# A change to a kernel

A Trainium2 kernel in raw Bass. Each change is traced through the code before it is run; then its result is given, and at the end why.

## The inputs

The reference program's inputs, by name, type and shape:

~~~text
x: float32 [1, 512, 512]
ctx_1024: float32 [1, 8192, 512]
L0_xattn_Wq: float32 [512, 512]
L0_xattn_bq: float32 [512]
L0_xattn_Wk: float32 [512, 512]
L0_xattn_bk: float32 [512]
L0_xattn_Wv: float32 [512, 512]
L0_xattn_bv: float32 [512]
L0_xattn_Wo: float32 [512, 512]
L0_xattn_bo: float32 [512]
L0_attn_W_qkv: float32 [512, 1536]
L0_attn_qn_w: float32 [512]
L0_attn_kn_w: float32 [512]
L0_attn_W_out: float32 [512, 512]
L0_attn_b_out: float32 [512]
L0_ffn_Wr: float32 [512, 8]
L0_ffn_router_bias: float32 [8]
L0_ffn_Wg: float32 [4, 512, 256]
L0_ffn_Wu: float32 [4, 512, 256]
L0_ffn_Wd: float32 [4, 256, 512]
L0_ffn_conv_w: float32 [4, 1, 512]
L0_ffn_conv_b: float32 [512]
~~~

## The kernel

This version passes the check below. Parts that the changes do not touch are left out, as marked.

~~~python
from contextlib import ExitStack
import concourse.bass as bass
from concourse import mybir
ALU = mybir.AluOpType
ACT = mybir.ActivationFunctionType
AX = mybir.AxisListType
F32 = mybir.dt.float32
F32R = mybir.dt.float32r
P = 128
D = 512
C = D // P
T = 512
TT = T // P
KEYS = 8192
PK = 2 * P
# ... lines 16 to 21 stand in the diff
PB = 4
CNB = 3
HALF = T // 2
# ... lines 25 to 28 left out
TOP_EPS = 1e-9
DH = 32
HG = P // DH
# ... lines 32 to 39 stand in the diff
SUB_LEAD = 8
PAIRED = ((NSB - 1) * SB - 2, NSB * SB - 2)
E = 8
# ... lines 43 to 60 left out
NROWS = 3 * D + E
def perceiver_block(nc, x, ctx_t, ctx_n, wq_t, wk_in, wv_in, wo_t, wqkv_in, wout_in, pieces, cols_in, rows_in, out):
    with ExitStack() as stack:
        def sb(name, shape, dt=F32, on=stack):
            return on.enter_context(nc.sbuf_tensor(name, shape, dt))
        def sem(name):
            return stack.enter_context(nc.semaphore(name))
        bank = stack.enter_context(nc.psum_tensor("bank", [P, 8, 512], F32))
        ident = sb("ident", [P, P])
# ... lines 70 to 78 left out
        ones = sb("ones", [P, 1])
# ... lines 80 to 89 left out
        def at(kib, name, shape, dt=F32):
            size = 4
            for n in shape[1:]:
                size *= n
            assert kib * 1024 + size <= ARENA * 1024
            return nc.alloc_sbuf_tensor_at(name, shape, dt, offset=base + int(kib * 1024))
# ... lines 96 to 100 left out
        xT = parts(0, "xT", [P, C, T])
# ... lines 102 to 109 left out
        qT = parts(112, "qT", [P, C, T])
        qb = at(164, "qb", [P, C, T])
# ... lines 112 to 115 left out
        qk = parts(144, "qk", [P, C, T])
        raw_t = [at(48 + 4 * b, f"raw_t{b}", [P, C, PK]) for b in range(2)]
        raw_n = [at(56 + 4 * b, f"raw_n{b}", [P, 2, D]) for b in range(2)]
        ct = [parts(128 + 8 * b, f"ct{b}", [P, C, PK]) for b in range(2)]
        cn = [parts((112, 120, 160)[b], f"cn{b}", [P, 2, D]) for b in range(CNB)]
# ... lines 121 to 127 stand in the diff
        acc = xn
# ... lines 129 to 137 stand in the diff
        w2 = {"k": parts(16, "w2_k", [P, C, D]), "out": parts(144, "w2_out", [P, C, D]),
              "q": parts(96, "w2_q", [P, C, D]), "v": parts(112, "w2_v", [P, C, D])}
        w2_raw = {"k": at(24, "w2_k_raw", [P, C, D]), "out": at(152, "w2_out_raw", [P, C, D]),
                  "q": at(104, "w2_q_raw", [P, C, D]), "v": at(56, "w2_v_raw", [P, C, D])}
        wout = w2["out"]
        square = at(48, "square", [P, D])
        qs = at(64, "qs", [P, TT, D])
# ... lines 145 to 151 stand in the diff
        late = at(94, "late", [P, 512])
        def late_stat(a, *dims):
# ... lines 154 to 176 left out
        order = {(kind, e): n for n, (kind, e) in enumerate(PIECES)}
        xf = at(160, "xf", [P, C, PAD + T])
        score_rows = at(168.25, "score_rows", [2 * E, T])
# ... lines 180 to 223 left out
        ones_ready = sem("ones_ready")
# ... lines 225 to 239 left out
        qb_step = sem("qb_step")
        wr_high = sem("wr_high")
        wr_ready = sem("wr_ready")
# ... lines 243 to 249 stand in the diff
        cnh_ready = sem("cnh_ready")
        cnl_ready = sem("cnl_ready")
# ... lines 252 to 260 stand in the diff
        sub_done = sem("sub_done")
        ph_ready = sem("ph_ready")
# ... lines 263 to 268 left out
        acc_scaled = sem("acc_scaled")
# ... lines 270 to 283 left out
        v_ready = sem("v_ready")
        qn_row_loaded = sem("qn_row_loaded")
# ... lines 286 to 290 left out
        qn_ready = sem("qn_ready")
        kv_psum = sem("kv_psum")
        kvf_ready = sem("kvf_ready")
        kvh_ready = sem("kvh_ready")
# ... lines 295 to 321 left out
        def wait(eng, s, n):
            if isinstance(n, int) and n <= 0:
                return
            eng.wait_ge(s, n)
# ... lines 326 to 329 left out
        def _(sp):
            def load_weights(e):
                sp.dma_start(wv_raw[:, e, :], wv_in[e]).then_inc(wv_loaded[e], 16)
                sp.dma_start(wo_raw[:, e, :], wo_t[e]).then_inc(wo_loaded[e], 16)
            def load_x(t):
                sp.dma_start(xs[:, t, :], x[t]).then_inc(x_loaded[t], 16)
# ... lines 336 to 343 left out
            for e in range(C):
                sp.dma_start(wq_raw[:, e, :], wq_t[e]).then_inc(wq_loaded[e], 16)
            sp.dma_start(cols[:], cols_in).then_inc(cols_loaded, 16)
            sp.dma_start(wk_raw[:], wk_in).then_inc(wk_loaded, 16)
            for b in range(2):
                sp.dma_start(raw_t[b][:], ctx_t[b]).then_inc(rawt_loaded[b], 16)
            sp.dma_start(rows[:], rows_in[0:NROWS].partition_broadcast(P)).then_inc(rows_loaded, 16)
            for b in range(2):
                sp.dma_start(raw_n[b][:], ctx_n[b]).then_inc(rawn_loaded[b], 16)
            for p in range(2, NP + AHEAD // 2):
                if p < NP:
                    sp.wait_ge(ctl_ready, p - 1)
                    sp.dma_start(raw_t[p % 2][:], ctx_t[p]).then_inc(rawt_loaded[p % 2], 16)
# ... lines 357 to 363 stand in the diff
                n = p - AHEAD // 2 + 2
                if 2 <= n < NP:
                    sp.wait_ge(cnl_ready, n - 1)
                    sp.dma_start(raw_n[n % 2][:], ctx_n[n]).then_inc(rawn_loaded[n % 2], 16)
            sp.wait_ge(cnl_ready, NP)
            sp.dma_start(w2_raw["v"][:], wqkv_in[2]).then_inc(w2_loaded["v"], 16)
# ... lines 370 to 375 stand in the diff
                sp.wait_ge(piece_ready, n - 1)
                sp.dma_start(piece_raw[n % 2][:], pieces[n]).then_inc(piece_loaded[n % 2], 16)
            for t in range(TT):
                sp.wait_ge(out_ready, t + 1)
                sp.dma_start(out[t], xs[:, t, :]).then_inc(out_stored, 16)
            sp.wait_ge(out_stored, 16 * TT)
        @block.gpsimd
        def _(pool):
            pool.memset(ident[:], 0.0).then_inc(ident_ready, 1)
            pool.wait_ge(ident_ready, 1)
            pool.affine_select(out=ident[:], in_=ident[:], compare_op=ALU.not_equal, fill=1.0, base=0,
                               pattern=[[-1, P]], channel_multiplier=1).then_inc(ident_ready, 1)
            def split_wo(e):
# ... lines 389 to 391 left out
                pool.tensor_tensor(wo[1][:, e, :], wo_raw[:, e, :], wo[0][:, e, :].bitcast(F32), ALU.subtract).then_inc(wo_ready, 1)
            pool.memset(ones[:], 1.0).then_inc(ones_ready, 1)
            for e in range(1, C):
                split_wo(e)
            for e in range(C):
                pool.wait_ge(wq_high, e + 1)
                pool.tensor_tensor(wq[1][:, e, :], wq_raw[:, e, :], wq[0][:, e, :].bitcast(F32), ALU.subtract).then_inc(wq_ready, 1)
            pool.wait_ge(wk_high, 1)
            pool.tensor_tensor(wk[1][:], wk_raw[:], wk[0][:].bitcast(F32), ALU.subtract).then_inc(wk_ready, 1)
# ... lines 401 to 405 left out
            pool.tensor_tensor(wr[:, :, 1, :], wr_raw, wr[:, :, 0, :].bitcast(F32), ALU.subtract).then_inc(wr_ready, 1)
            pool.wait_ge(wv_ready, C)
            pool.wait_ge(ctl_ready, 2)
            for e in range(C):
# ... lines 410 to 414 left out
                pool.tensor_scalar(dst[:], wo_raw[:, e, :], col("bv", e), None, ALU.mult).then_inc(bv_step, 1)
# ... lines 416 to 434 left out
            def low_w2(name, h):
                part = slice(2 * h, 2 * h + 2)
                pool.wait_ge(w2_high, 2 * W2_ORDER.index(name) + h + 1)
                pool.tensor_tensor(w2[name][1][:, part, :], w2_raw[name][:, part, :], w2[name][0][:, part, :].bitcast(F32),
                                   ALU.subtract).then_inc(w2_ready, 1)
            def split_k2(h):
# ... lines 441 to 444 left out
                pool.tensor_tensor(w2["k"][1][:, part, :], w2_raw["k"][:, part, :], w2["k"][0][:, part, :].bitcast(F32),
                                   ALU.subtract).then_inc(k2_ready, 1)
            for p in range(NP):
                pool.wait_ge(cnh_ready, p + 1)
                pool.tensor_tensor(cn[p % CNB][1][:], raw_n[p % 2][:], cn[p % CNB][0][:].bitcast(F32),
                                   ALU.subtract).then_inc(cnl_ready, 1)
                if p in K2_SPLIT:
                    split_k2(K2_SPLIT[p])
                if 3 <= p % (SB // 2) < 3 + C and p > SB // 2:
                    n, c = p // (SB // 2), p % (SB // 2) - 3
                    pool.wait_ge(alpha_ready, n)
                    pool.wait_ge(acc_added, (n - 1) * C + c + 1)
                    pool.tensor_tensor(acc[:, c, :], acc[:, c, :], alpha_b[:], ALU.mult).then_inc(acc_scaled, 1)
# ... lines 458 to 461 left out
            def split_piece(n):
                pool.wait_ge(piece_loaded[n % 2], 16 * (n // 2 + 1))
                pool.tensor_copy(piece[n][0][:], piece_raw[n % 2][:]).then_inc(piece_high, 1)
                pool.wait_ge(piece_high, n + 1)
                pool.tensor_tensor(piece[n][1][:], piece_raw[n % 2][:], piece[n][0][:].bitcast(F32),
                                   ALU.subtract).then_inc(piece_ready, 1)
            pool.wait_ge(k_ready, 2)
            pool.tensor_tensor(k_sum[:], ks[:, 0, :], ks[:, 1, :], ALU.add).then_inc(k_sum_step, 1)
            split_piece(0)
            for t in range(2, TT):
# ... lines 472 to 483 stand in the diff
            pool.wait_ge(z_psum, TT)
            pool.memset(xf[:, :, 0:PAD], 0.0).then_inc(pads_ready, 1)
            for n in range(10, 12):
                split_piece(n)
# ... lines 488 to 491 left out
        S_BANKS = (4, 5)
        MISC = 7
# ... lines 494 to 496 left out
        X1_BANKS = (6, 7, 0, 1)
        KQV_BANKS = (4, 5, 2, 3, 6, 7)
        KSUM_BANK = 0
        QN_BANKS = (1, 4, 5, 0)
        KV_BANKS = (2, 3, 6, 7)
# ... lines 502 to 508 left out
        def _(act):
# ... lines 510 to 513 left out
            def high_xT(n, banks):
                t = n % TT
                act.wait_ge(xnT_psum, n + 1 if n < TT else n + 1 - TT)
                act.copy(xT[0][:, :, t * P:(t + 1) * P],
                         bank[:, banks[t], :].rearrange("p (c t) -> p c t", c=C)).then_inc(xh_ready, 1)
# ... lines 519 to 554 left out
            act.copy(wk[0][:], wk_raw[:]).then_inc(wk_high, 1)
            def high_ct(p):
                act.wait_ge(rawt_loaded[p % 2], 16 * (p // 2 + 1))
                wait(act, s_done, 2 * p - 2)
                act.copy(ct[p % 2][0][:], raw_t[p % 2][:]).then_inc(cth_ready, 1)
            def high_cn(p):
# ... lines 561 to 563 left out
                if p == 0:
                    act.wait_ge(init_done, 1)
                act.copy(cn[p % CNB][0][:], raw_n[p % 2][:]).then_inc(cnh_ready, 1)
# ... lines 567 to 573 left out
            for c in range(C):
                act.copy(wvo[0][:, c, :], bank[:, WVO_BANKS[c], :]).then_inc(wvoh_ready, 1)
            for c in range(C):
                act.wait_ge(qk_psum, c + 1)
                act.copy(qk[0][:, c, :], bank[:, Q_BANKS[c], :]).then_inc(qkh_ready, 1)
            def keep(i):
                act.wait_ge(s_done, i + 1)
                act.copy(ring[:, i % RING, :], bank[:, S_BANKS[i % 2], :]).then_inc(kept, 1)
            def exponents(q):
                act.wait_ge(sub_done, q + 1)
                if q >= PB:
                    act.wait_ge(pv_done, products_of(q - PB))
                act.activation(ph[q % PB][:], ring[:, q % RING, :], ACT.Exp, scale=SCALE).then_inc(ph_ready, 1)
                wait(act, den_done, q if p_bank(q) == p_bank(q - 1) else q - 1)
# ... lines 588 to 597 stand in the diff
            def high_w2(name, h):
                part = slice(2 * h, 2 * h + 2)
                act.wait_ge(w2_loaded[name], 16)
                act.copy(w2[name][0][:, part, :], w2_raw[name][:, part, :]).then_inc(w2_high, 1)
            for s in range(TILES + AHEAD):
                k = s - AHEAD
                if s % 2 == 0 and 2 <= s // 2 + 1 < NP:
                    high_ct(s // 2 + 1)
                if s % SB == 4 and s > 2 * SB and s // SB <= NSB:
# ... lines 607 to 614 stand in the diff
                    high_cn(k // 2 + 2)
                if k in W2_HIGH:
                    high_w2(*W2_HIGH[k])
            for c in range(C):
                act.wait_ge(acc_added, (NSB - 1) * C + c + 1)
# ... lines 620 to 630 stand in the diff
                wait(act, q_ssq, n)
                s = int(kind == "q")
                act.activation(square[:], bank[:, KQV_BANKS[PROJECTIONS.index((kind, t)) % 6], :], ACT.Square,
                               accum_out=ssq[:, t, s:s + 1]).then_inc(q_ssq, 1)
            def root(kind, t):
                s = int(kind == "q")
                act.wait_ge(ms_ready, SQUARES.index((kind, t)) + 1)
                act.activation(rms[:, t, s:s + 1], rms[:, t, s:s + 1], ACT.Sqrt).then_inc(rms_ready, 1)
            def copy_v(t):
                act.wait_ge(v2_psum, t + 1)
# ... lines 641 to 655 stand in the diff
            for kind, t in SQUARES[2:]:
# ... lines 657 to 673 stand in the diff
                act.wait_ge(xl_ready, 4 * TT + t + 1)
                act.copy(xf[:, :, PAD + t * P:PAD + (t + 1) * P],
# ... lines 676 to 680 left out
            high_xT(4 * TT, X2_BANKS)
            std_of(2 * TT + 2)
            high_xT(4 * TT + 1, X2_BANKS)
            apply_of(2 * TT + 2)
            high_xT(4 * TT + 2, X2_BANKS)
            std_of(2 * TT + 3)
            apply_of(2 * TT + 3)
            high_xT(4 * TT + 3, X2_BANKS)
            for t in range(TT):
                whole_xT(t)
            def high_hid(m):
                act.wait_ge(hid_full_ready, m + 1)
                wait(act, down_psum, (m - 2) * TT)
                act.copy(hid[m % 3][0][:], hid_full[m % 2][:]).then_inc(hidh_ready, 1)
            for m in range(M):
                act.wait_ge(g_psum, m + 1)
                wait(act, hid_full_ready, m - 1)
# ... lines 698 to 700 left out
                if m == 1:
                    act.wait_ge(route_psum, 1)
                    act.copy(score_rows[:], bank[0:2 * E, 4, :]).then_inc(rows_ready, 1)
                    act.wait_ge(route_step, 1)
                    act.activation(sig[:], logits[:], ACT.Sigmoid).then_inc(sig_ready, 1)
                if 2 <= m < 2 + TT:
                    t = m - 2
                    act.wait_ge(cw_ready, 1)
                    wait(act, xs_added, 2 * (t - 1))
# ... lines 710 to 712 left out
        def _(dve):
# ... lines 714 to 729 left out
            def low_xT(n, banks):
                t = n % TT
                dve.wait_ge(xh_ready, n + 1)
                dve.tensor_tensor(xT[1][:, :, t * P:(t + 1) * P],
                                  bank[:, banks[t], :].rearrange("p (c t) -> p c t", c=C),
                                  xT[0][:, :, t * P:(t + 1) * P].bitcast(F32), ALU.subtract).then_inc(xl_ready, 1)
# ... lines 736 to 756 left out
            low_xT(1, XT_BANKS)
            low_xT(2, XT_BANKS)
            low_xT(3, XT_BANKS)
            def low_ct(p):
                dve.wait_ge(cth_ready, p + 1)
                dve.tensor_tensor(ct[p % 2][1][:], raw_t[p % 2][:], ct[p % 2][0][:].bitcast(F32),
                                  ALU.subtract).then_inc(ctl_ready, 1)
            dve.wait_ge(cols_loaded, 16)
            for c in range(C):
                dve.wait_ge(qTh_ready, c + 1)
                dve.scalar_tensor_tensor(out=qT[1][:, c, :], in0=bank[:, Q_BANKS[c], :], scalar=col("bq", c),
                                         in1=qT[0][:, c, :].bitcast(F32), op0=ALU.add, op1=ALU.subtract).then_inc(qTl_ready, 1)
                dve.tensor_scalar(qb[:, c, :], bank[:, Q_BANKS[c], :], col("bq", c), col("bk", c), ALU.add,
                                  ALU.mult).then_inc(qb_step, 1)
            for c in range(C):
                dve.wait_ge(wvoh_ready, c + 1)
                dve.tensor_tensor(wvo[1][:, c, :], bank[:, WVO_BANKS[c], :], wvo[0][:, c, :].bitcast(F32),
                                  ALU.subtract).then_inc(wvol_ready, 1)
            for n in range(2):
                low_ct(n)
            for c in range(C):
                dve.wait_ge(qkh_ready, c + 1)
                dve.tensor_tensor(qk[1][:, c, :], bank[:, Q_BANKS[c], :], qk[0][:, c, :].bitcast(F32),
                                  ALU.subtract).then_inc(qkl_ready, 1)
            dve.memset(run_max[:], LOWEST).then_inc(run_cleared, 1)
            def sum_key_terms():
                dve.wait_ge(qb_step, C)
# ... lines 784 to 792 stand in the diff
            def low_on(c):
                dve.wait_ge(xh_ready, TT + c + 1)
                dve.tensor_tensor(onT[1][:, c, :], acc[:, c, :], onT[0][:, c, :].bitcast(F32),
                                  ALU.subtract).then_inc(xl_ready, 1)
            def peak(i):
# ... lines 798 to 822 stand in the diff
                dve.tensor_tensor(alpha_b[:], shift_b[(n - 1) % 2][:], shift_b[n % 2][:],
                                  ALU.subtract).then_inc(alpha_diff, 1)
            def lower_by_shift(q):
                dve.wait_ge(shiftb_ready, q // SB + 1)
                dve.wait_ge(kept, q + 1)
                dve.tensor_tensor(ring[:, q % RING, :], ring[:, q % RING, :], shift_b[q // SB % 2][:],
                                  ALU.subtract).then_inc(sub_done, 1)
            def low_p(q):
# ... lines 831 to 834 left out
                dve.tensor_tensor(pl[q % PB][:], bank[:, p_bank(q), :], ph[q % PB][:].bitcast(F32),
                                  ALU.subtract).then_inc(pl_ready, 1)
            def add_den(q):
                n = q // SB
# ... lines 839 to 842 left out
                if q % SB == 0:
                    dve.wait_ge(alpha_ready, n)
                    dve.tensor_tensor(psum_keys[:], psum_keys[:], alpha_b[:], ALU.mult).then_inc(den_step, 1)
                    dve.wait_ge(den_step, n)
                dve.tensor_tensor(psum_keys[:], psum_keys[:], bank[:, p_bank(q), :], ALU.add).then_inc(den_done, 1)
            def add_acc(n, c):
                last = (n + 1) * SB - 1
# ... lines 850 to 855 left out
                else:
                    dve.wait_ge(acc_scaled, (n - 1) * C + c + 1)
                    dve.tensor_tensor(acc[:, c, :], acc[:, c, :], bank[:, c, :], ALU.add).then_inc(acc_added, 1)
            def lowered_by(k):
                n = (k + LEAD) // SB
                if n != NSB - 2 or k + LEAD < 0:
                    return min(k + LEAD + 1, TILES)
                twice = n * SB + 2 * (k + LEAD - n * SB) + 2
                return min((n + 1) * SB, max(k + LEAD + 1, min(k + SUB_LEAD, twice)))
            lowered = 0
            for s in range(TILES + AHEAD - LEAD + 1):
                k = s - AHEAD
                if k > 0 and k % SB == 0:
                    for c in range(C):
                        add_acc(k // SB - 1, c)
# ... lines 871 to 874 left out
                    low_p(k + LEAD - 1)
                    add_den(k + LEAD - 1)
# ... lines 877 to 889 stand in the diff
            dve.reciprocal(inv_den[:], bank[:, MISC, 0:TT]).then_inc(inv_ready, 1)
            for c in range(C):
                add_acc(NSB - 1, c)
# ... lines 893 to 896 left out
            dve.wait_ge(bo_added, TT)
            for t in range(TT):
# ... lines 899 to 910 stand in the diff
                dve.tensor_scalar(rms[:, t, 0:1], ssq[:, t, 0:1], 1.0 / D, RMS_EPS, ALU.mult, ALU.add).then_inc(ms_ready, 1)
                dve.wait_ge(rms_ready, n + 1)
                dve.reciprocal(rrms[:, t, 0:1], rms[:, t, 0:1]).then_inc(rrms_ready, 1)
                dve.wait_ge(rrms_ready, t + 1)
                dve.scalar_tensor_tensor(out=ks[:, t, :], in0=bank[:, KQV_BANKS[PROJECTIONS.index(("k", t)) % 6], :],
                                         scalar=rrms[:, t, 0:1], in1=row("kn"), op0=ALU.mult, op1=ALU.mult).then_inc(kw_ready, 1)
                dve.wait_ge(kw_ready, t + 1)
                dve.tensor_scalar(ks[:, t, :], ks[:, t, :], 0.0, None, ALU.max).then_inc(k_ready, 1)
            def weigh_q(t):
                dve.wait_ge(q_ssq, SQUARES.index(("q", t)) + 1)
                dve.tensor_scalar(rms[:, t, 1:2], ssq[:, t, 1:2], DEN_EPS * DEN_EPS / D, DEN_EPS * DEN_EPS * RMS_EPS, ALU.mult,
                                  ALU.add).then_inc(ms_ready, 1)
                if t == 0:
                    dve.wait_ge(qn_row_loaded, 16)
                dve.tensor_tensor(qs[:, t, :], bank[:, KQV_BANKS[PROJECTIONS.index(("q", t)) % 6], :], qn_row[:],
                                  ALU.mult).then_inc(qw_ready, 1)
            def normalise_q(t):
                dve.wait_ge(qw_ready, t + 1)
                dve.wait_ge(ksumb_psum, 1)
                wait(dve, q_k_summed, t)
                dve.scalar_tensor_tensor(out=q_k[:], in0=qs[:, t, :], scalar=0.0, in1=bank[:, KSUM_BANK, :], op0=ALU.max,
                                         op1=ALU.mult).then_inc(q_k_ready, 1)
                dve.wait_ge(q_k_ready, t + 1)
                dve.reduce_sum(norm[:, t, :], q_k[:].rearrange("p (h e) -> p h e", e=DH), AX.X).then_inc(q_k_summed, 1)
# ... lines 935 to 941 left out
                dve.scalar_tensor_tensor(out=heads, in0=heads, scalar=0.0,
                                         in1=rnorm[:, t, :].unsqueeze(2).to_broadcast([P, C * HG, DH]), op0=ALU.max,
                                         op1=ALU.mult).then_inc(qn_ready, 1)
            def mask_kv(c):
# ... lines 946 to 978 stand in the diff
            for c in range(C):
                dve.wait_ge(kvwh_ready, c + 1)
                dve.tensor_tensor(kvw[1][:, c, :], bank[:, KVW_BANKS[c], :], kvw[0][:, c, :].bitcast(F32),
                                  ALU.subtract).then_inc(kvwl_ready, 1)
            for t in range(TT):
# ... lines 984 to 988 left out
                if t >= 2:
                    low_xT(4 * TT + 2 * (t - 2), X2_BANKS)
                ln_scale(2 * TT + t)
                if t == 2:
                    low_xT(4 * TT + 1, X2_BANKS)
            low_xT(4 * TT + 3, X2_BANKS)
# ... lines 995 to 999 left out
            def router():
                dve.wait_ge(scoreT_psum, 1)
                halves = bank[:, 5, 0:TT * 2 * E].rearrange("p (t s e) -> p t e s", t=TT, s=2)
                dve.reduce_sum(logits[:], halves, AX.X).then_inc(route_step, 1)
                rc[0] += 1
                dve.wait_ge(sig_ready, 1)
                route(dve.tensor_tensor(biased[:], sig[:], row("rb").unsqueeze(1).to_broadcast([P, TT, E]), ALU.add))
                for t in range(TT):
                    mine = biased[:, t, :].unsqueeze(2).to_broadcast([P, E, E])
# ... lines 1009 to 1089 left out
        def _(pe):
            def transpose_tile(src, t, dst):
                for c in range(C):
                    ins = pe.transpose(bank[:, dst, c * P:(c + 1) * P], src[:, t, c * P:(c + 1) * P], ident[:])
                return ins
# ... lines 1095 to 1134 left out
            for c in range(C):
                for e in range(C):
                    if c == 0:
                        pe.wait_ge(qTl_ready, e + 1)
                    if e == 0:
                        pe.wait_ge(qb_step, c + 1)
# ... lines 1141 to 1143 left out
            def scores(i):
# ... lines 1145 to 1149 left out
                wait(pe, max_done, i - 1)
                dst = S_BANKS[j]
# ... lines 1152 to 1160 left out
            def weighted(q, c):
                first, final = q % SB == 0, q % SB == SB - 1
# ... lines 1163 to 1167 left out
            def values(q):
                pe.wait_ge(cnl_ready, q // 2 + 1)
                pe.wait_ge(pl_ready, q + 1)
                for c in range(C):
                    if q % SB == 0 and q > 0:
# ... lines 1173 to 1190 stand in the diff
            for s in range(TILES + AHEAD - 2):
# ... lines 1192 to 1211 stand in the diff
                    for c in range(C):
                        paired(k, c)
# ... lines 1214 to 1217 left out
            for c in range(C):
                weighted(TILES - 2, c).then_inc(pv_done, 1)
# ... lines 1220 to 1226 stand in the diff
            def transpose_x1(t):
                pe.wait_ge(xn_ready, TT + t + 1)
                transpose_tile(xn, t, X1_BANKS[t]).then_inc(xnT_psum, 1)
# ... lines 1230 to 1232 left out
            for t in range(TT):
                if t == 0:
                    pe.wait_ge(xl_ready, TT + 1)
                if Y_BANKS[t] < C:
                    pe.wait_ge(acc_added, (NSB - 1) * C + Y_BANKS[t] + 1)
# ... lines 1238 to 1247 left out
            def transpose_q(t):
                pe.wait_ge(qn_ready, t + 1)
                if t in (1, 2):
                    pe.wait_ge(q_ssq, SQUARES.index(("q", t + 1)) + 1)
                transpose_tile(qs, t, QN_BANKS[t]).then_inc(xnT_psum, 1)
            def projection(n):
                kind, t = PROJECTIONS[n]
                if n < 4:
                    pe.wait_ge(x1_ready, n + 1)
                else:
                    before, u = PROJECTIONS[n - 6] if n >= 6 else ("x", n - 4)
                    if before == "x":
                        pe.wait_ge(xl_ready, 2 * TT + u + 1)
                    elif before == "k":
                        pe.wait_ge(kw_ready, u + 1)
                    else:
                        pe.wait_ge(qw_ready, u + 1)
                        pe.wait_ge(q_ssq, SQUARES.index((before, u)) + 1)
                pe.wait_ge(xl_ready, 2 * TT + t + 1)
                w, done = {"k": (w2["k"], k2_psum), "q": (w2["q"], q2_psum), "v": (w2["v"], v2_psum)}[kind]
                project(KQV_BANKS[n % 6], [cut(xT, c, t * P, (t + 1) * P) for c in range(C)],
# ... lines 1269 to 1274 stand in the diff
            pe.wait_ge(k2_ready, 2)
            projection(0)
            transpose_x1(2)
# ... lines 1278 to 1305 stand in the diff
                project(KVW_BANKS[c], [cut(kv_t, c, 0, P)], [cut(wout, c, 0, D)]).then_inc(kvw_psum, 1)
            def transpose_x2(t):
# ... lines 1308 to 1328 left out
            def expert(kind, e, chunks):
                return [w[:].rearrange("p (c n) -> p c n", c=chunks) for w in piece[order[kind, e]]]
            def gates(m, part=slice(0, T)):
# ... lines 1332 to 1334 left out
                wait(pe, silu_ready, m - 1)
# ... lines 1336 to 1339 left out
            def values(m, part=slice(0, T)):
                e, i = m // IC, m % IC
                pe.wait_ge(piece_ready, order["u", e] + 1)
                wait(pe, hid_full_ready, m - 1)
# ... lines 1344 to 1431 left out
~~~

## The check

Each version is built for the chip and then run in the instruction-level simulator with its race detector on. The run must end, and the outputs must be finite and agree with the reference within bounds. A version can fail by a data race, a semaphore race, a deadlock, NaN or inf, wrong values, a read of memory that it has not written, or a refusal by the build. The simulator fills memory that was never written with NaN and refuses most reads of bytes that still belong to an earlier tile.

## Change 1, to the kernel above

~~~diff
--- before.py
+++ after.py
@@ -16,6 +16,8 @@
 NP = KEYS // PK
 TILES = KEYS // P
 SB = 16
+QB = 32
+TB = T // QB
 NSB = TILES // SB
 AHEAD = SB + 6
 RING = 22
@@ -32,8 +34,7 @@
 W2_ORDER = ("out", "q", "v")
 W2_HIGH = {55: ("out", 0), 57: ("out", 1)}
 W2_LOW_ORDER = ("q", "out", "v")
-PROJECTIONS = (("k", 0), ("k", 1), ("q", 0), ("k", 2), ("k", 3), ("q", 1), ("q", 2), ("q", 3), ("v", 0), ("v", 1), ("v", 2),
-               ("v", 3))
+PROJECTIONS = [(kind, t) for kind in "kqv" for t in range(TT)]
 SQUARES = [(kind, t) for kind, t in PROJECTIONS if kind != "v"]
 K2_SPLIT = {17: 0, 18: 1}
 LEAD = 3
@@ -121,7 +122,8 @@
         ring = at(64, "ring", [P, RING, T])
         ph = [at((0, 2, 4, 176)[b], f"ph{b}", [P, T], F32R) for b in range(PB)]
         pl = [at((6, 8, 10, 178)[b], f"pl{b}", [P, T], F32R) for b in range(PB)]
-        top = [at(12 + 2 * b, f"top{b}", [P, T]) for b in range(2)]
+        top = at(12, "top", [P, T])
+        flipped = at(14, "flipped", [P, T])
         shift_b = [at(108 + 2 * b, f"shift_b{b}", [P, T]) for b in range(2)]
         psum_keys = at(168, "psum_keys", [P, T])
         alpha_b = at(170, "alpha_b", [P, T])
@@ -129,9 +131,12 @@
         small = at(175.5, "small", [P, 11 * TT])
         def stat(n, width=1):
             return small[:, n * TT:(n + width) * TT]
-        block_max, run_max, shift_q, key_bias, biased_max, inv_den = (stat(n) for n in range(6))
+        inv_den = stat(0)
+        parts_max = at(173.5, "parts_max", [P, QB // 8, TB])
+        shift_q = at(173.5 + 0.25, "shift_q", [P, TB])
+        block_max, run_max, key_bias, biased_max = (at(173.5 + 0.3125 + n / 16, f"by_32_{n}", [QB, TB]) for n in range(4))
         kvmask = at(172.5, "kvmask", [P, P])
-        qn_row = at(173.5, "qn_row", [P, D])
+        qn_row = at(170.25, "qn_row", [P, D])
         lower = at(173.25, "lower", [P, E, E])
         wr = at(175.6875, "wr", [P, C, 2, E], F32R)
         onT = parts(80, "onT", [P, C, T])
@@ -145,7 +150,6 @@
         ks = at(72, "ks", [P, TT, D])
         vs = at(80, "vs", [P, TT, D])
         kv_t = parts(88, "kv_t", [P, C, P])
-        kv_full = at(168.25, "kv_full", [P, C, P])
         k_sum = at(168.25, "k_sum", [P, D])
         q_k = at(50, "q_k", [P, D])
         kvw = (at(160, "kvw_h", [P, C, D], F32R), at(48, "kvw_l", [P, C, D], F32R))
@@ -243,7 +247,6 @@
         qk_psum = sem("qk_psum")
         qkh_ready = sem("qkh_ready")
         qkl_ready = sem("qkl_ready")
-        keyb_psum = sem("keyb_psum")
         init_done = sem("init_done")
         cth_ready = sem("cth_ready")
         ctl_ready = sem("ctl_ready")
@@ -252,9 +255,9 @@
         s_done = sem("s_done")
         kept = sem("kept")
         max_done = sem("max_done")
-        top_psum = sem("top_psum")
         top_step = sem("top_step")
-        shift_psum = sem("shift_psum")
+        key_step = sem("key_step")
+        shift_ready_q = sem("shift_ready_q")
         shiftb_ready = sem("shiftb_ready")
         alpha_diff = sem("alpha_diff")
         alpha_ready = sem("alpha_ready")
@@ -357,7 +360,6 @@
                 if p == 24:
                     sp.wait_ge(bo_added, TT)
                     sp.dma_start(w2_raw["k"][:], wqkv_in[1]).then_inc(w2_loaded["k"], 16)
-                    sp.dma_start(qn_row[:], rows_in[NROWS:NROWS + D].partition_broadcast(P)).then_inc(qn_row_loaded, 16)
                 if p == NP + 5:
                     sp.wait_ge(s_done, TILES)
                     sp.dma_start(w2_raw["out"][:], wout_in).then_inc(w2_loaded["out"], 16)
@@ -370,6 +372,8 @@
             sp.wait_ge(exp_done, TILES)
             sp.dma_start(w2_raw["q"][:], wqkv_in[0]).then_inc(w2_loaded["q"], 16)
             sp.wait_ge(pv_done, TILES * C)
+            sp.wait_ge(acc_scaled, (NSB - 1) * C)
+            sp.dma_start(qn_row[:], rows_in[NROWS:NROWS + D].partition_broadcast(P)).then_inc(qn_row_loaded, 16)
             for n in range(2):
                 sp.dma_start(piece_raw[n][:], pieces[n]).then_inc(piece_loaded[n], 16)
             for n in range(2, len(PIECES)):
@@ -472,12 +476,12 @@
                 pool.wait_ge(k_ready, t + 1)
                 pool.wait_ge(k_sum_step, t - 1)
                 pool.tensor_tensor(k_sum[:], k_sum[:], ks[:, t, :], ALU.add).then_inc(k_sum_step, 1)
-            for n in range(1, 3):
-                split_piece(n)
             pool.wait_ge(xn_ready, 2 * TT)
+            pool.wait_ge(qn_ready, TT)
             for t in range(TT):
                 pool.tensor_tensor(xs[:, t, :], xs[:, t, :], row("b_out"), ALU.add).then_inc(bout_added, 1)
-            split_piece(3)
+            for n in range(1, 4):
+                split_piece(n)
             pool.wait_ge(v2_psum, TT)
             for n in range(4, 10):
                 split_piece(n)
@@ -588,10 +592,6 @@
                 if p_bank(q) == S_BANKS[1]:
                     act.wait_ge(max_done, TILES)
                 act.activation(bank[:, p_bank(q), :], ring[:, q % RING, :], ACT.Exp, scale=SCALE).then_inc(exp_done, 1)
-            def spread_shift(n):
-                act.wait_ge(shift_psum, n + 1)
-                wait(act, sub_done, (n - 1) * SB)
-                act.copy(shift_b[n % 2][:], bank[:, MISC, :]).then_inc(shiftb_ready, 1)
             def rescale(n):
                 act.wait_ge(alpha_diff, n)
                 act.activation(alpha_b[:], alpha_b[:], ACT.Exp, scale=SCALE).then_inc(alpha_ready, 1)
@@ -607,8 +607,6 @@
                     rescale(s // SB - 1)
                 if 0 <= k + LEAD < TILES:
                     exponents(k + LEAD)
-                if s % SB == 2 and s > SB and s // SB <= NSB:
-                    spread_shift(s // SB - 1)
                 if s < TILES:
                     keep(s)
                 if k % 2 == 0 and 0 <= k // 2 + 2 < NP:
@@ -620,11 +618,15 @@
                 act.copy(onT[0][:, c, :], acc[:, c, :]).then_inc(xh_ready, 1)
             for h in range(2):
                 high_w2("q", h)
+            for h in range(2):
+                high_w2("v", h)
             for t in range(TT):
-                if t >= 2:
-                    high_xT(2 * TT + t - 2, X1_BANKS)
                 std_of(TT + t)
+                if t == 1:
+                    high_xT(2 * TT, X1_BANKS)
                 apply_of(TT + t)
+                if t == 1:
+                    high_xT(2 * TT + 1, X1_BANKS)
             def square_of(kind, t):
                 n = SQUARES.index((kind, t))
                 act.wait_ge(k2_psum if kind == "k" else q2_psum, t + 1)
@@ -641,15 +643,13 @@
                 act.copy(vs[:, t, :], bank[:, KQV_BANKS[PROJECTIONS.index(("v", t)) % 6], :]).then_inc(v_ready, 1)
             def high_kv(c):
                 act.wait_ge(kvf_ready, c + 1)
-                act.copy(kv_t[0][:, c, :], kv_full[:, c, :]).then_inc(kvh_ready, 1)
+                act.copy(kv_t[0][:, c, :], bank[:, KV_BANKS[c], 0:P]).then_inc(kvh_ready, 1)
             def high_kvw(c):
                 act.wait_ge(kvw_psum, c + 1)
                 act.copy(kvw[0][:, c, :], bank[:, KVW_BANKS[c], :]).then_inc(kvwh_ready, 1)
-            high_w2("v", 0)
             square_of("k", 0)
             high_xT(2 * TT + 2, X1_BANKS)
             root("k", 0)
-            high_w2("v", 1)
             square_of("k", 1)
             high_xT(2 * TT + 3, X1_BANKS)
             root("k", 1)
@@ -657,17 +657,15 @@
                 square_of(kind, t)
                 root(kind, t)
             copy_v(0)
+            high_xT(3 * TT, QN_BANKS)
             copy_v(1)
-            high_xT(3 * TT, QN_BANKS)
+            high_xT(3 * TT + 1, QN_BANKS)
             copy_v(2)
-            high_xT(3 * TT + 1, QN_BANKS)
+            high_xT(3 * TT + 2, QN_BANKS)
             copy_v(3)
-            high_xT(3 * TT + 2, QN_BANKS)
-            high_kv(0)
-            high_kv(1)
             high_xT(3 * TT + 3, QN_BANKS)
-            high_kv(2)
-            high_kv(3)
+            for c in range(C):
+                high_kv(c)
             for c in range(C):
                 high_kvw(c)
             def whole_xT(t):
@@ -784,9 +782,19 @@
                 dve.tensor_tensor(qb[:, 0:2, :], qb[:, 0:2, :], qb[:, 2:4, :], ALU.add).then_inc(qb_step, 1)
                 dve.wait_ge(qb_step, C + 1)
                 dve.tensor_tensor(qb[:, 0, :], qb[:, 0, :], qb[:, 1, :], ALU.add).then_inc(qb_step, 1)
+            def gather_parts(sem, count):
+                for g in range(1, P // QB):
+                    dve.tensor_copy(parts_max[0:QB, g, :], parts_max[g * QB:(g + 1) * QB, 0, :]).then_inc(sem, 1)
+                dve.wait_ge(sem, count + P // QB - 1)
+            def key_terms():
+                dve.wait_ge(qb_step, C + 2)
+                dve.transpose(flipped[:], qb[:, 0, :]).then_inc(key_step, 1)
+                dve.wait_ge(key_step, 1)
+                dve.reduce_sum(parts_max[:, 0, :], flipped[:].rearrange("p (b k) -> p b k", k=QB), AX.X).then_inc(key_step, 1)
+                dve.wait_ge(key_step, 2)
+                gather_parts(key_step, 2)
+                dve.reduce_sum(key_bias[:], parts_max[0:QB].rearrange("p g b -> p b g"), AX.X).then_inc(init_done, 1)
             def biases():
-                dve.wait_ge(keyb_psum, 1)
-                dve.tensor_copy(key_bias[:], bank[:, MISC, 0:TT]).then_inc(init_done, 1)
                 dve.wait_ge(bv_psum, 1)
                 dve.wait_ge(rows_loaded, 16)
                 dve.tensor_tensor(y_bias[:], row("bo"), bank[:, BV_BANK, :], ALU.add).then_inc(y_bias_ready, 1)
@@ -798,25 +806,38 @@
                 n, first = i // SB, i % SB == 0
                 dve.wait_ge(kept, i + 1)
                 if first:
-                    dve.tensor_copy(top[n % 2][:], bank[:, S_BANKS[i % 2], :]).then_inc(max_done, 1)
+                    if n > 0:
+                        dve.wait_ge(top_step, STEPS * (n - 1) + 1)
+                    dve.tensor_copy(top[:], bank[:, S_BANKS[i % 2], :]).then_inc(max_done, 1)
                 else:
                     dve.wait_ge(max_done, i)
-                    dve.tensor_tensor(top[n % 2][:], top[n % 2][:], bank[:, S_BANKS[i % 2], :],
+                    dve.tensor_tensor(top[:], top[:], bank[:, S_BANKS[i % 2], :],
                                       ALU.max).then_inc(max_done, 1)
+            STEPS = 8
+            def flip_top(n):
+                dve.wait_ge(max_done, (n + 1) * SB)
+                dve.transpose(flipped[:], top[:]).then_inc(top_step, 1)
+                dve.wait_ge(top_step, STEPS * n + 1)
+                dve.reduce_max(parts_max[:, 0, :], flipped[:].rearrange("p (b k) -> p b k", k=QB), AX.X).then_inc(top_step, 1)
             def new_shift(n):
-                dve.wait_ge(top_psum, n + 1)
+                dve.wait_ge(top_step, STEPS * n + 2)
+                gather_parts(top_step, STEPS * n + 2)
+                dve.reduce_max(block_max[:], parts_max[0:QB].rearrange("p g b -> p b g"), AX.X).then_inc(top_step, 1)
+                dve.wait_ge(top_step, STEPS * n + 6)
                 if n == 0:
                     dve.wait_ge(run_cleared, 1)
                     dve.wait_ge(init_done, 1)
-                dve.reduce_max(block_max[:], bank[:, MISC, :].rearrange("p (t k) -> p t k", t=TT),
-                               AX.X).then_inc(top_step, 1)
-                dve.wait_ge(top_step, 4 * n + 1)
                 dve.tensor_tensor(biased_max[:], block_max[:], key_bias[:], ALU.add).then_inc(top_step, 1)
-                dve.wait_ge(top_step, 4 * n + 2)
+                dve.wait_ge(top_step, STEPS * n + 7)
                 dve.tensor_tensor(run_max[:], run_max[:], biased_max[:], ALU.max).then_inc(top_step, 1)
-                dve.wait_ge(top_step, 4 * n + 3)
-                wait(dve, shift_psum, n)
-                dve.tensor_tensor(shift_q[:], run_max[:], key_bias[:], ALU.subtract).then_inc(top_step, 1)
+                dve.wait_ge(top_step, STEPS * n + 8)
+                for g in range(P // QB):
+                    dve.tensor_tensor(shift_q[g * QB:(g + 1) * QB, :], run_max[:], key_bias[:],
+                                      ALU.subtract).then_inc(shift_ready_q, 1)
+            def spread_shift(n):
+                dve.wait_ge(shift_ready_q, P // QB * (n + 1))
+                dve.transpose(shift_b[n % 2][:].rearrange("p (b k) -> p b k", k=QB),
+                              shift_q[:].unsqueeze(2).to_broadcast([P, TB, QB])).then_inc(shiftb_ready, 1)
             def shrink(n):
                 dve.wait_ge(shiftb_ready, n + 1)
                 wait(dve, acc_scaled, (n - 1) * C)
@@ -877,13 +898,19 @@
                 if s % 2 == 0 and 2 <= s // 2 + 1 < NP:
                     low_ct(s // 2 + 1)
                 if s % SB == 0 and s > 0 and s // SB <= NSB:
+                    flip_top(s // SB - 1)
+                if s % SB == 1 and s > SB and s // SB <= NSB:
                     new_shift(s // SB - 1)
+                if s % SB == 2 and s > SB and s // SB <= NSB:
+                    spread_shift(s // SB - 1)
                 if s % SB == 3 and s > 2 * SB and s // SB <= NSB:
                     shrink(s // SB - 1)
                 if s < TILES:
                     peak(s)
                 if s == 1:
                     sum_key_terms()
+                if s == 3:
+                    key_terms()
                 if s == 8:
                     biases()
             dve.wait_ge(den_psum, 1)
@@ -899,12 +926,11 @@
                 dve.wait_ge(y_psum, t + 1)
                 dve.scalar_tensor_tensor(out=xs[:, t, :], in0=bank[:, Y_BANKS[t], :], scalar=inv_den[:, t:t + 1],
                                          in1=xs[:, t, :], op0=ALU.mult, op1=ALU.add).then_inc(x1_ready, 1)
-                if t == 2:
-                    low_xT(2 * TT, X1_BANKS)
+                if t >= 2:
+                    low_xT(2 * TT + t - 2, X1_BANKS)
                 dve.wait_ge(x1_ready, t + 1)
                 ln_stats(TT + t)
                 ln_scale(TT + t)
-            low_xT(2 * TT + 1, X1_BANKS)
             def k_of(t):
                 n = SQUARES.index(("k", t))
                 dve.wait_ge(q_ssq, n + 1)
@@ -946,33 +972,34 @@
                 if c == 0:
                     dve.wait_ge(masks_ready, MASKS)
                 dve.wait_ge(kv_psum, c + 1)
-                dve.tensor_tensor(kv_full[:, c, :], bank[:, KV_BANKS[c], 0:P], kvmask[:], ALU.mult).then_inc(kvf_ready, 1)
+                dve.tensor_tensor(bank[:, KV_BANKS[c], 0:P], bank[:, KV_BANKS[c], 0:P], kvmask[:], ALU.mult).then_inc(kvf_ready, 1)
             def low_kv(c):
                 dve.wait_ge(kvh_ready, c + 1)
-                dve.tensor_tensor(kv_t[1][:, c, :], kv_full[:, c, :], kv_t[0][:, c, :].bitcast(F32),
+                dve.tensor_tensor(kv_t[1][:, c, :], bank[:, KV_BANKS[c], 0:P], kv_t[0][:, c, :].bitcast(F32),
                                   ALU.subtract).then_inc(kvl_ready, 1)
             k_of(0)
             low_xT(2 * TT + 2, X1_BANKS)
             k_of(1)
             low_xT(2 * TT + 3, X1_BANKS)
-            weigh_q(0)
             k_of(2)
             k_of(3)
-            for t in range(1, TT):
-                weigh_q(t)
+            weigh_q(0)
+            weigh_q(1)
             normalise_q(0)
+            weigh_q(2)
             normalise_q(1)
             low_xT(3 * TT, QN_BANKS)
+            weigh_q(3)
             normalise_q(2)
             low_xT(3 * TT + 1, QN_BANKS)
             normalise_q(3)
             low_xT(3 * TT + 2, QN_BANKS)
             mask_kv(0)
+            low_xT(3 * TT + 3, QN_BANKS)
             mask_kv(1)
             low_kv(0)
+            mask_kv(2)
             low_kv(1)
-            mask_kv(2)
-            low_xT(3 * TT + 3, QN_BANKS)
             mask_kv(3)
             low_kv(2)
             low_kv(3)
@@ -1173,18 +1200,6 @@
                         pe.wait_ge(acc_added, (q // SB - 1) * C + c + 1)
                     ins = weighted(q, c)
                     ins.then_inc(pv_done, 1)
-            def transpose_top(n):
-                pe.wait_ge(max_done, (n + 1) * SB)
-                if n == 0:
-                    pe.wait_ge(init_done, 1)
-                else:
-                    pe.wait_ge(shiftb_ready, n)
-                transpose_tile(top[n % 2][:].unsqueeze(1), 0, MISC).then_inc(top_psum, 1)
-            def transpose_shift(n):
-                pe.wait_ge(top_step, 4 * (n + 1))
-                for t in range(TT):
-                    ins = pe.transpose(bank[:, MISC, t * P:(t + 1) * P], shift_q[:, t:t + 1].to_broadcast([P, P]), ident[:])
-                ins.then_inc(shift_psum, 1)
             def paired(q, c):
                 weighted(q, c).then_inc(pv_done, 1)
                 weighted(q + 1, c).then_inc(pv_done, 1)
@@ -1192,20 +1207,10 @@
                 k = s - AHEAD
                 if s < TILES:
                     scores(s)
-                if s == 4:
-                    pe.wait_ge(qb_step, C + 2)
-                    pe.wait_ge(ones_ready, 1)
-                    for n in range(TT):
-                        ins = pe.matmul(bank[:, MISC, n:n + 1], qb[:, 0, n * P:(n + 1) * P], ones[:], start=True, stop=True)
-                    ins.then_inc(keyb_psum, 1)
                 if s == 6:
                     pe.wait_ge(bv_step, 2 * C - 1)
                     pe.matmul(bank[:, BV_BANK, :], ones[:].to_broadcast([P, P]), bv_wo[:], start=True,
                               stop=True).then_inc(bv_psum, 1)
-                if s % SB == 0 and s > 0 and s // SB <= NSB:
-                    transpose_top(s // SB - 1)
-                if s % SB == 2 and s > SB and s // SB <= NSB:
-                    transpose_shift(s // SB - 1)
                 if k in PAIRED:
                     pe.wait_ge(cnl_ready, k // 2 + 1)
                     pe.wait_ge(pl_ready, k + 2)
@@ -1220,7 +1225,6 @@
                 weighted(TILES - 1, c).then_inc(pv_done, 1)
                 if c == 0:
                     pe.wait_ge(den_done, TILES)
-                    pe.wait_ge(shiftb_ready, NSB)
                     for t in range(TT):
                         ins = pe.matmul(bank[:, MISC, t:t + 1], psum_keys[:, t * P:(t + 1) * P], ones[:], start=True, stop=True)
                     ins.then_inc(den_psum, 1)
@@ -1269,6 +1273,8 @@
                         [cut(w, c, 0, D) for c in range(C)]).then_inc(done, 1)
             def key_value(c):
                 for t in range(TT):
+                    if c == 0:
+                        pe.wait_ge(v_ready, t + 1)
                     ins = pe.matmul(bank[:, KV_BANKS[c], 0:P], vs[:, t, c * P:(c + 1) * P], ks[:, t, c * P:(c + 1) * P],
                                     start=(t == 0), stop=(t == TT - 1))
                 ins.then_inc(kv_psum, 1)
@@ -1278,28 +1284,23 @@
             projection(1)
             transpose_x1(3)
             pe.wait_ge(w2_ready, 2)
-            for n in range(2, 7):
-                projection(n)
+            projection(2)
+            projection(3)
+            projection(4)
+            projection(5)
             pe.wait_ge(k_sum_step, TT - 1)
             pe.wait_ge(xl_ready, 2 * TT + 3)
             pe.matmul(bank[:, KSUM_BANK, :], ones[:].to_broadcast([P, P]), k_sum[:], start=True,
                       stop=True).then_inc(ksumb_psum, 1)
+            projection(6)
             projection(7)
             pe.wait_ge(w2_ready, 2 * len(W2_ORDER))
-            projection(8)
-            projection(9)
-            transpose_q(0)
-            projection(10)
-            transpose_q(1)
-            projection(11)
-            transpose_q(2)
+            for t in range(TT):
+                projection(8 + t)
+                transpose_q(t)
             pe.wait_ge(k_ready, TT)
-            pe.wait_ge(v_ready, TT)
-            key_value(0)
-            key_value(1)
-            transpose_q(3)
-            key_value(2)
-            key_value(3)
+            for c in range(C):
+                key_value(c)
             for c in range(C):
                 pe.wait_ge(kvl_ready, c + 1)
                 pe.wait_ge(xl_ready, 3 * TT + c + 1)
~~~

### Trace

1. Hunks in order.
- Constants: QB=32, TB=16; PROJECTIONS becomes k0..3, q0..3, v0..3, so SQUARES is k0..3, q0..3.
- Memory: single `top` at 12 and `flipped` at 14; `parts_max`, `shift_q` and four `[32,16]` statistics from 173.5; `qn_row` moves to 170.25; `kv_full` is gone.
- Semaphores: `keyb_psum`, `top_psum`, `shift_psum` out; `key_step`, `shift_ready_q` in.
- SP: the `qn_row` load moves after `pv_done` and `acc_scaled`.
- Pool: `split_piece(1..2)` moves later, and a `qn_ready` wait is added.
- ACT: `spread_shift` removed; `high_w2("v")` and the `high_xT` calls move.
- DVE: key bias and block maxima through 32x32 transposes; the q/k/v tail is reordered; `mask_kv` works in PSUM.
- PE: MISC transposes and the key-bias matmul removed; the projection tail is reordered and v waits are added.

2. Addresses. `parts_max` is 4*16*4 = 256 B, 173.5 to 173.75. `shift_q` is 64 B, to 173.8125. Four 64 B tensors end at 174.0625, below `small` at 175.5, and `lower` ends at 173.5. These are clear of one another.

3. Is `qn_row` (170.25 to 172.25) loaded over a live `alpha_b` (170 to 172)? Pool's readers are covered by `sp.wait_ge(acc_scaled, (NSB - 1) * C)`. DVE's reader is `add_den`. PE waits `den_done, TILES` before the `weighted(TILES - 1, c)` calls for c=1..3, so `pv_done` = TILES*C covers it. `k_sum` ends at 170.25.

4. Transpose algebra for the key bias. `flipped[32i+r, 32j+c] = qb[32i+c, 32j+r]`. Reducing over c gives group i's part for token 32j+r. Three copies bring groups 1..3 to partitions 0..31, and the last reduce adds four groups. `key_step` runs 1, 2, then 5, matching `gather_parts(key_step, 2)`. `init_done` follows, so `high_cn(0)` keeps its guard.

5. `top_step` per block: transpose 1, reduce 2, copies 3 to 5, block reduce 6, bias 7, run 8. The waits for n=0 are 1, 2, 5, 6, 7, 8; for n=3 they are 25, 26, 29, 30, 31, 32. `shift_ready_q` reaches 4(n+1). For the spread, out[32i+a, 32j+b] = shift_q[32i+b, j], which is the shift of token 32j+b on every partition, as wanted.

6. Can `spread_shift(n)` overwrite a `shift_b` in use? Block n is spread at s=16(n+1)+2, and the first q of block n is lowered at s=16n+19, one trip later. Block n-2, which holds the same slot, ended a whole block earlier on the same engine, and its reads are covered by the wait for `shift_ready_q`, which later DVE instructions raise. The wait `shiftb_ready, q // SB + 1` orders the new read.

7. Removed PE waits. `ones_ready` at s=4 guarded `ones`, which the BV matmul at s=6 reads. The remaining wait is `bv_step, 2*C-1`, whose instructions Pool issues after `memset(ones)`. A Pool core takes its shares in order, and an instruction's completion joins all eight cores, so the memset is finished by then. MISC's den matmul follows `den_done, TILES`, which comes after every DVE use; the early users of that bank are on omitted lines.

8. Attention exit. ACT runs std(4), apply(4), std(5), high_xT(8), apply(5), high_xT(9). DVE's `low_xT(8)` at t=2 and `low_xT(9)` at t=3 need only ACT work fed by `ln_stats` and `ln_scale` of t<=1. PE's transposes 0 and 1 stand in omitted lines; nothing printed makes a cycle. `high_w2("v")` comes after ACT has waited for all last `acc_added`, so cn0 is free.

9. Projections and banks. n=0..11 use banks 4,5,2,3,6,7,4,5,2,3,6,7. n=6 and 7 wait `kw_ready` 1 and 2; n=8 and 9 wait 3 and 4; n=10 and 11 wait `qw_ready` 1 and 2 and `q_ssq` 5 and 6. The ksum matmul needs `k_sum_step` 3 and `xl_ready` 11, both met after `k_of(3)` and `low_xT(10)`. PE can therefore reach projection(8), which needs the v weights, and then `transpose_q(0)` with `qn_ready` 1.

10. Does the ACT order in the q tail agree with the DVE order? ACT runs `for kind, t in SQUARES[2:]: square_of(kind, t); root(kind, t)`, so k2, k3, q0, q1, q2, q3, and only then `copy_v(0)` and `high_xT(3 * TT, QN_BANKS)`. The last root is q3, whose SQUARES index is 7, so it waits `ms_ready` >= 8.

11. Who gives the eighth `ms_ready`? `k_of(0..3)` give 1 to 4. `weigh_q(0..3)` give 5 to 8. DVE's new order is weigh 0, weigh 1, normalise 0, weigh 2, normalise 1, `low_xT(3 * TT, QN_BANKS)`, weigh 3. At `low_xT(12)` the count stands at 7.

12. What does `low_xT(12)` wait for? `dve.wait_ge(xh_ready, n + 1)` is 13. `xh_ready` increments are 4 at the first norm, 4 for onT and 4 for n=8..11, making 12. The 13th is ACT's `high_xT(12)`, issued after `root("q", 3)`. So ACT waits at `ms_ready` 8 for `weigh_q(3)`, while DVE waits at `xh_ready` 13 for an ACT instruction behind that root.

13. Could another increment break the cycle? The omitted part of `normalise_q` (935 to 941) might hold semaphores, but `root` maps `ms_ready` exactly to SQUARES order, one per square, so no extra count is plausible. Before the change `weigh_q(1..3)` all preceded `normalise_q(0)`, so DVE never met `low_xT(3 * TT, QN_BANKS)` or a later `low_xT` with a weigh outstanding. PE cannot help either: `square_of("q", 3)` gets its `q2_psum` from projection(7), and ACT then stands at the root.

14. Remaining places. `mask_kv` in place and ACT's read of the same bank are chained by `kvf_ready`. `low_kv` waits `kvh_ready`; its two inputs are one PSUM and one SBUF, which is legal. DVE masking bank 3 while ACT copies bank 2 touches different banks. Pool's new `qn_ready, TT` wait never completes here, but only as a consequence of the stall.

15. Weighing. The shift rewrite closes on counts and layout. The two-engine cycle of steps 10 to 12 exists on every schedule, since both queues are in order, and nothing certain was found before it. The forecast is a hang in the q tail, with ACT at `root("q", 3)` and DVE at `low_xT(3 * TT, ...)`.

Verdict before the run: it deadlocks (chance of passing: 3 in 100).

### Result

The version deadlocked.

~~~text
DeadlockException: Deadlock detected!
simulate(): machine quiescent with 30 timeline(s) still parked — deadlock:
  core 0 I-1433: parked on SemWait { wait: SyncWait { sync_type: semaphore, id: 209, ant_name: Some("ms_ready"), wait_mode: sem_ge_imm, wait_value: Some(8), wait_reg: None }, receive_overhead_ns: 8 }
  core 0 I-2771: parked on SemWait { wait: SyncWait { sync_type: semaphore, id: 165, ant_name: Some("xh_ready"), wait_mode: sem_ge_imm, wait_value: Some(13), wait_reg: None }, receive_overhead_ns: 7 }
[cut]
~~~

## Trying a fix

Steps 10 to 12 found it. I-1433, `ms_ready` at 8, matches ACT's `root("q", 3)`; I-2771, `xh_ready` at 13, matches DVE's `low_xT(3 * TT, QN_BANKS)`. The rest is cut. `weigh_q(3)` must precede that call, since the root that it feeds stands before `high_xT(3 * TT, QN_BANKS)`.

~~~diff
--- before.py
+++ after.py
@@ -989,6 +989,6 @@
             weigh_q(2)
             normalise_q(1)
+            weigh_q(3)
             low_xT(3 * TT, QN_BANKS)
-            weigh_q(3)
             normalise_q(2)
             low_xT(3 * TT + 1, QN_BANKS)
~~~

`weigh_q(3)` needs only `q_ssq` 8, from projection(7), which waits for nothing behind `low_xT(12)`. Its eighth `ms_ready` frees the root, then `high_xT(12)`. Counts do not change, and banks 4 and 5 are still weighed before `normalise_q(1)` and `normalise_q(2)` release their transposes. The later `low_xT` and `mask_kv` calls close too. The risk is a second fault in the rewritten shift, the moved `qn_row` or left-out lines such as `KVW_BANKS`, which the hang may have hidden. Chance of passing: 82 in 100.

The patched version passed the check.

The pass confirms that issuing `weigh_q(3)` ahead of `low_xT(3 * TT, QN_BANKS)` cures the hang; the patched version was not run on a chip. It gives up only the change's placing of that one call. No second fault showed, but no run tested the shift rewrite, the moved `qn_row` load or the new `mask_kv` alone. The forecast's "The later `low_xT` and `mask_kv` calls close too" rested partly on left-out lines.

## Why change 1 failed

The deciding rule is that an in-order queue cannot reach an instruction behind a wait that has not been met, so two waits on two engines never end when each needs an increment that is queued behind the other. It comes from the code's waits, together with the strict FIFO that the Trainium skill's "TensorE: Matmul & The Clock Gate" gives for the ScalarE and VectorE queues. What protected these lines before the change was the issue order of DVE alone, as step 13 recounts. By that rule a chip would hang too; not run there.

The trace in hindsight. The forecast was right. Steps 10 to 12 decided it, and they hold.

Step 13 guessed about left-out lines of `normalise_q` ("no extra count is plausible"); the parked wait on 8 settles that no extra increment arrived. Steps 7 and 8 also touched omitted lines, on the early users of MISC and on the first two X1 transposes. The patched version keeps the new shift path, the moved `qn_row` load and the in-place `mask_kv`, and the check found no fault in them together.

To carry over. When calls on in-order engines are reordered, write the issue orders side by side and, for each wait, check that the increment it needs is not queued, directly or through further engines, behind a wait on something this engine issues only later. Here one `weigh_q` moved behind one `low_xT` was enough to close a cycle.
